# A change to a kernel

A Trainium2 kernel in Tile. Each change is traced through the code before it is run; then its result is given, and at the end why.

## The inputs

From the reference program:

~~~python
kernel_name = 'mk_cond_resid_d2_seqx_r4_6ac99e'
_drawn_inputs = setup_inputs
def setup_inputs(seed: int=0):
    np.random.seed(seed)
    _w = jnp.asarray
    def _rec_inputs():
        import jax
        import jax.numpy as jnp
        _rk = jax.random.key(seed)
        x = -0.000125 + 0.9999 * jax.random.normal(jax.random.fold_in(_rk, 1), (16, 256, 256), jnp.float32)
        _lenS = 256 - jax.random.randint(jax.random.fold_in(_rk, 7), (16,), 0, max(1, 256 // 4) + 1, jnp.int32)
        _lenS2 = 256 - jax.random.randint(jax.random.fold_in(_rk, 8), (16,), 0, max(1, 256 // 4) + 1, jnp.int32)
        cond_1024 = jax.random.uniform(jax.random.fold_in(_rk, 11), (16, 256), jnp.float32, 0.0, 0.999927)
        return (x, cond_1024)
    x, cond_1024 = _rec_inputs()
    def _L0_cond_setup():
        import jax, jax.numpy as jnp
        import numpy as np
        DT = 0.001
        key = jax.random.key(seed)
        k1, k2 = jax.random.split(key)
        inputs = jax.random.normal(k1, (16, 512, 256), dtype=jnp.float32)
        initial_state = jax.random.uniform(k2, (16, 256), dtype=jnp.float32)
        return {'inputs': inputs, 'initial_state': initial_state}
    _L0_cond_all = _L0_cond_setup()
    _L0_cond_in = {k: v for k, v in _L0_cond_all.items() if k in ()}
    del _L0_cond_all
    def _L1_cond_setup():
        import jax, jax.numpy as jnp
        import numpy as np
        D, HS, HE, E, K = (256, 512, 256, 8, 2)
        B, T = (4, 256)
        N_SHARED = 1
        key = jax.random.key(seed)
        ks = jax.random.split(key, 9)
        g = lambda k, shape, s: jax.random.normal(k, shape, jnp.float32) * s
        return {'x': g(ks[0], (B, T, D), 1.0), 't_emb': g(ks[1], (B, D), 1.0), 'router_W': g(ks[2], (2 * D, E), 0.01), 'router_bias': jnp.zeros((E,), jnp.float32), 'w1': g(ks[3], (D, HS), 0.02), 'w3': g(ks[4], (D, HS), 0.02), 'w2': g(ks[5], (HS, D), 0.02), 'W1e': g(ks[6], (E, D, HE), 0.02), 'W2e': g(ks[7], (E, HE, D), 0.02)}
    _L1_cond_all = _L1_cond_setup()
    _L1_cond_in = {k: v for k, v in _L1_cond_all.items() if k in ('router_W', 'router_bias', 'w1', 'w3', 'w2', 'W1e', 'W2e')}
    del _L1_cond_all
    return {'x': x, 'cond_1024': cond_1024, 'L1_cond_router_W': _L1_cond_in['router_W'], 'L1_cond_router_bias': _L1_cond_in['router_bias'], 'L1_cond_w1': _L1_cond_in['w1'], 'L1_cond_w3': _L1_cond_in['w3'], 'L1_cond_w2': _L1_cond_in['w2'], 'L1_cond_W1e': _L1_cond_in['W1e'], 'L1_cond_W2e': _L1_cond_in['W2e']}
def setup_inputs(seed=0):
    import zlib
    import numpy as np
    out = dict(_drawn_inputs(seed))
    spreads = {'L1_cond_router_bias': (0.0, 0.646)}
    factors = {'L1_cond_router_W': 5.024, 'L1_cond_W1e': 4.891, 'L1_cond_W2e': 4.037}
    for name, (base, spread) in spreads.items():
        noise = np.random.default_rng([zlib.crc32(name.encode()), seed]).standard_normal(out[name].shape)
        drawn = base * np.exp(spread * noise) if base else spread * noise
        out[name] = jnp.asarray(drawn.astype(out[name].dtype))
    for name, factor in factors.items():
        out[name] = (out[name] * factor).astype(out[name].dtype)
    return out
~~~

## The kernel

This version passes the check below. Lines that stand in the diff are not repeated here, as marked.

~~~python
from contextlib import ExitStack
import numpy as np
import concourse.bass as bass
import concourse.tile as tile
from concourse import mybir
from concourse.ap import dram_disjoint_views
from concourse.bass import ts
from concourse.masks import make_identity
from concourse._compat import with_exitstack
F32 = mybir.dt.float32
BF16 = mybir.dt.bfloat16
I32 = mybir.dt.int32
AF = mybir.ActivationFunctionType
ALU = mybir.AluOpType
AX = mybir.AxisListType
PSUM = bass.MemoryType.PSUM
DRAM = bass.MemoryType.DRAM
PE = mybir.EngineType.PE
SP = mybir.EngineType.SP
ACT = mybir.EngineType.Activation
DT = 0.001
SPIKE = float(np.float32(1.0) / np.float32(DT))
THIRD = float(np.float32(1.0) / np.float32(3.0))
BIG = 3.0e38
LOWEST = -87.0
P = 128
# ... lines 27 to 33 stand in the diff
    tc: tile.TileContext,
    x: bass.AP,
    cond: bass.AP,
    router_w: bass.AP,
    router_b: bass.AP,
    w1: bass.AP,
    w3: bass.AP,
    w2: bass.AP,
    w1e: bass.AP,
    w2e: bass.AP,
    out: bass.AP,
):
    nc = tc.nc
    B, T, D = x.shape
    HS = w1.shape[1]
    E, _, HE = w1e.shape
    NT = B * T
    KD = D // P
    KH = HE // P
# ... lines 53 to 64 stand in the diff
    tmp = ctx.enter_context(tc.tile_pool(name="tmp", bufs=1))
    rt = ctx.enter_context(tc.tile_pool(name="rt", bufs=2))
# ... lines 67 to 87 stand in the diff
    nc.scalar.dma_start(out=rw_n, in_=router_w.rearrange("(k p) e -> p k e", p=P))
    rb = const.tile([P, E], F32)
    nc.scalar.dma_start(out=rb, in_=router_b.partition_broadcast(P))
    w1_sb = const.tile([P, KD, HS], F32)
# ... lines 92 to 107 stand in the diff
            nc.sync.dma_start(
                out=we_v[:, es, KD + k], in_=w2e[es, ts(k, P), :].rearrange("e p d -> p e d")
# ... lines 110 to 116 stand in the diff
    region = const.tile([P, J, E], F32)
# ... lines 118 to 129 stand in the diff
    nc.gpsimd.memset(before_b, 1.0)
    nc.gpsimd.affine_select(
        out=before_b,
        in_=before_b,
        compare_op=ALU.is_gt,
        fill=0.0,
        base=0,
        pattern=[[1, P]],
        channel_multiplier=-1,
# ... lines 139 to 236 stand in the diff
                nc.tensor.matmul(
                    pl[ts(j, 32), :],
                    lhsT=rw[:, k, :],
                    rhs=x1[:, k, ts(j, P)],
# ... lines 241 to 286 stand in the diff
            nc.tensor.matmul(
                pr[:, d:, :], lhsT=ones_b, rhs=hot[:, : J - d, :], start=False, stop=False
            )
        nc.tensor.matmul(
            pr,
            lhsT=ones_b,
            rhs=counts_b[i % 2][:, None, :].to_broadcast([P, J, E]),
            start=False,
            stop=True,
# ... lines 296 to 394 stand in the diff
    nc.vector.tensor_tensor(ends_i, pcnt, region[:, 0, :], ALU.add)
    FITS = "made on the chip from counts that add up to the number of rows"
    for e in range(E):
        eng, dma = ((SP, nc.sync), (ACT, nc.scalar))[e % 2]
        end = nc.values_load(
            ends_i[0:1, e : e + 1],
            engines=[eng],
            min_val=e * REGION,
# ... lines 403 to 409 stand in the diff
    nblk = const.tile([P, E], F32)
    nc.vector.tensor_copy(nblk, nblk_i)
    ends = const.tile([P, E], F32)
    nc.vector.tensor_tensor_scan(ends, keep[:, 1 : E + 1], nblk, 0.0, ALU.mult, ALU.add)
    past = const.tile([P, E], F32)
    nc.vector.tensor_scalar(past, ends, bidx, None, ALU.is_le)
    which = const.tile([P, 1], F32)
    nc.vector.tensor_reduce(which, past, AX.X, ALU.add)
    nc.vector.tensor_tensor(past, past, nblk, ALU.mult)
    first = const.tile([P, 1], F32)
    nc.vector.tensor_reduce(first, past, AX.X, ALU.add)
    nc.vector.tensor_tensor(first, bidx, first, ALU.subtract)
    nc.vector.tensor_scalar(first, first, float(P), None, ALU.mult)
    table_f = const.tile([P, 2], F32)
# ... lines 424 to 457 stand in the diff
        pt = p_t.tile([P, KD, P], F32, tag="pt", name=f"p{name}")
        for k in range(KD):
            nc.tensor.transpose(pt[:, k, :], src[:, ts(k, P)], ident)
        t = blk.tile([P, KD, P], F32, tag=tag, name=name)
# ... lines 462 to 468 stand in the diff
            engines=[PE],
            min_val=0,
            max_val=(E - 1) * EW,
            skip_runtime_bounds_check_because=FITS,
        )
        block[b]["off"] = off
        xt = block[b].pop("xt")
        ph = p_h.tile([P, HE], F32, tag="ph", name=f"phe_{b}")
        for k in range(KD):
            nc.tensor.matmul(
                ph,
                lhsT=xt[:, k, :],
                rhs=we[:, bass.ds(off + k * HE, HE)],
                start=(k == 0),
                stop=(k == KD - 1),
            )
        hb = blk.tile([P, HE], F32, tag="hb", name=f"hb_{b}")
        nc.scalar.activation(hb, ph, AF.Gelu)
        block[b]["hb"] = hb
    def turn_h(b):
        block[b]["ht"] = turn(block[b].pop("hb"), f"hbt_{b}", "hbt", nc.vector.tensor_copy)
    def down(b):
        off, ht = block[b]["off"], block[b].pop("ht")
        py = p_acc.tile([P, D], F32, tag="acc", name=f"py_{b}")
        for k in range(KH):
            nc.tensor.matmul(
                py,
                lhsT=ht[:, k, :],
                rhs=we[:, bass.ds(off + KD * HE + k * D, D)],
# ... lines 498 to 508 stand in the diff
        if b + AHEAD < NBLK:
            load_block(b + AHEAD)
        if b < NBLK:
            turn_x(b)
        if 0 <= b - 3 < NBLK:
            down(b - 3)
        if 0 <= b - 2 < NBLK:
# ... lines 516 to 558 stand in the diff
    "x",
    "cond_1024",
    "L1_cond_router_W",
    "L1_cond_router_bias",
    "L1_cond_w1",
    "L1_cond_w3",
    "L1_cond_w2",
    "L1_cond_W1e",
    "L1_cond_W2e",
]
def kernel(**inputs):
    import concourse.bacc as _bacc
    import concourse.tile as _tile
    from concourse.bass_utils import run_bass_kernel_spmd as _run
    nc = _bacc.Bacc("TRN2", target_bir_lowering=False, num_devices=1)
    arrays, args = {}, []
    for name in _INS:
        a = np.ascontiguousarray(inputs[name])
        arrays[f"in_{name}_dram"] = a
        args.append(
            nc.dram_tensor(
                f"in_{name}_dram", a.shape, mybir.dt.from_np(a.dtype), kind="ExternalInput"
            ).ap()
        )
    args.append(
        nc.dram_tensor("out_0_dram", inputs["x"].shape, F32, kind="ExternalOutput").ap()
    )
    with _tile.TileContext(nc) as tc:
        kernel_body(tc, *args)
    r = _run(nc, [arrays], core_ids=[0])
    return r.results[0]["out_0_dram"]
~~~

## The check

Each version is built for the chip and then run in the instruction-level simulator with its race detector on. The run must end, and the outputs must be finite and agree with the reference within bounds. A version can fail by a data race, a semaphore race, a deadlock, NaN or inf, wrong values, a read of memory that it has not written, or a refusal by the build. The simulator fills memory that was never written with NaN and refuses most reads of bytes that still belong to an earlier tile. Tile gives a tile its slot at its first write; tiles of one tag take their slots in the order in which the code first writes them, while other ready work may be reordered; a deadlock over slots is found when the kernel is built. The race detector takes semaphore waits and drains, with what follows from them, as order. Queue order serves between TensorE's matmuls and transposes, except in the row-tile case below; on another engine it does not order a compute instruction's write after an earlier compute instruction's read, whatever the distance. It also counts as data races, when nothing orders them, two engines on one PSUM bank and 32-partition quadrant, reads included; two matmuls from different row tiles of one tiling mode into one bank and quadrant; and two Pool instructions in which different Q7 cores both read or both write the same 16 partitions, the cores being counted from each operand's start partition. A wait on an engine's compute instruction covers its earlier compute instructions. Most reads of SBUF or PSUM bytes last written under another tensor's name are refused, padding included.

## Change 1, to the kernel above

~~~diff
--- before.py
+++ after.py
@@ -27,7 +27,6 @@
 N = 512
 SEG = 16
 TOPK = 2
-EARLY = 5
 @with_exitstack
 def kernel_body(
     ctx: ExitStack,
@@ -53,12 +52,14 @@
     KS = HS // P
     NB = N // T
     J = N // P
+    G = KD * NB
     NCHUNK = NT // N
+    NTT = NT // P
     NSEG = T // SEG
     NBLK = NT * TOPK // P + E - 1
     REGION = NT + P
-    SPARE = (E - 1) * P
     EW = KD * HE + KH * D
+    ROW = D + 2
     const = ctx.enter_context(tc.tile_pool(name="const", bufs=1))
     xin = ctx.enter_context(tc.tile_pool(name="xin", bufs=2))
     prep = ctx.enter_context(tc.tile_pool(name="prep", bufs=2))
@@ -67,21 +68,26 @@
     keepp = ctx.enter_context(tc.tile_pool(name="keepp", bufs=NCHUNK))
     hid = ctx.enter_context(tc.tile_pool(name="hid", bufs=2))
     blk = ctx.enter_context(tc.tile_pool(name="blk", bufs=3))
-    gat = ctx.enter_context(tc.tile_pool(name="gat", bufs=12))
+    back = ctx.enter_context(tc.tile_pool(name="back", bufs=2))
     dram = ctx.enter_context(tc.tile_pool(name="dram", bufs=1, space=DRAM))
-    p_h = ctx.enter_context(tc.tile_pool(name="p_h", bufs=4, space=PSUM))
-    p_t = ctx.enter_context(tc.tile_pool(name="p_t", bufs=2, space=PSUM))
+    p_h = ctx.enter_context(tc.tile_pool(name="p_h", bufs=3, space=PSUM))
+    p_t = ctx.enter_context(tc.tile_pool(name="p_t", bufs=3, space=PSUM))
     p_acc = ctx.enter_context(tc.tile_pool(name="p_acc", bufs=2, space=PSUM))
     xf = x.rearrange("b t d -> (b t) d")
     of = out.rearrange("b t d -> (b t) d")
-    xs = dram.tile([E * REGION + SPARE, D], F32, name="xs")
-    ys = dram.tile([NBLK * P, D], F32, name="ys")
-    xs_w = dram_disjoint_views(xs, NT * TOPK // P + E + 1)
-    def load_x(i):
+    xs = dram.tile([E * REGION + P, ROW], F32, name="xs")
+    ys = dram.tile([NT * TOPK + P, D], F32, name="ys")
+    NPAIR = NT * TOPK // P
+    xs_w = dram_disjoint_views(xs, NPAIR + E + 1)
+    ys_w = dram_disjoint_views(ys, NBLK)
+    def load_x(i, pieces=1):
         xn = xin.tile([P, J, D], F32, tag="xn", name=f"xn_{i}")
-        nc.sync.dma_start(out=xn, in_=xf[ts(i, N), :].rearrange("(j p) d -> p j d", p=P))
+        src = xf[ts(i, N), :].rearrange("(j p) d -> p j d", p=P)
+        for h in range(pieces):
+            js = ts(h, J // pieces)
+            (nc.sync, nc.scalar)[h % 2].dma_start(out=xn[:, js], in_=src[:, js])
         return xn
-    xns = {0: load_x(0)}
+    xns = {0: load_x(0, 2)}
     cond_n = const.tile([B, D], F32)
     nc.scalar.dma_start(out=cond_n, in_=cond)
     rw_n = const.tile([P, 2 * KD, E], F32)
@@ -92,16 +98,15 @@
     w3_sb = const.tile([P, KD, HS], F32)
     w2_sb = const.tile([P, KS, D], F32)
     nc.sync.dma_start(out=w1_sb, in_=w1.rearrange("(k p) h -> p k h", p=P))
-    nc.scalar.dma_start(out=w3_sb, in_=w3.rearrange("(k p) h -> p k h", p=P))
+    nc.sync.dma_start(out=w3_sb, in_=w3.rearrange("(k p) h -> p k h", p=P))
+    xns[1] = load_x(1)
     nc.sync.dma_start(out=w2_sb, in_=w2.rearrange("(s p) d -> p s d", p=P))
-    xns[1] = load_x(1)
     we = const.tile([P, E * EW], F32)
     we_v = we.rearrange("p (e k h) -> p e k h", e=E, h=HE)
-    half = E // 2
-    for g in range(2):
-        es = ts(g, half)
+    def load_experts(g):
+        es = ts(g, 2)
         for k in range(KD):
-            nc.scalar.dma_start(
+            nc.sync.dma_start(
                 out=we_v[:, es, k], in_=w1e[es, ts(k, P), :].rearrange("e p h -> p e h")
             )
         for k in range(KH):
@@ -110,7 +115,7 @@
             )
     ident = const.tile([P, P], F32)
     make_identity(nc, ident)
-    keep = const.tile([P, KD * NB * T], F32)
+    keep = const.tile([P, KD * N], F32)
     nc.gpsimd.memset(keep, 1.0)
     nc.gpsimd.memset(keep.rearrange("p (s q) -> p s q", q=SEG)[:, :, 0:1], 0.0)
     order = const.tile([P, J, E], F32)
@@ -118,12 +123,6 @@
     for e in range(E):
         nc.gpsimd.memset(order[:, :, e : e + 1], float(E - e))
         nc.gpsimd.memset(region[:, :, e : e + 1], float(e * REGION))
-    zero = const.tile([P, D], F32)
-    nc.gpsimd.memset(zero, 0.0)
-    nc.sync.dma_start(
-        out=xs_w[NT * TOPK // P + E][E * REGION :, :].rearrange("(s p) d -> p s d", p=P),
-        in_=zero[:, None, :].to_broadcast([P, E - 1, D]),
-    )
     ones_b = const.tile([P, P], BF16)
     nc.gpsimd.memset(ones_b, 1.0)
     before_b = const.tile([P, P], BF16)
@@ -139,98 +138,150 @@
     )
     bidx_i = const.tile([P, 1], I32)
     nc.gpsimd.iota(bidx_i, pattern=[[0, 1]], base=0, channel_multiplier=1)
+    twice_i = const.tile([P, NTT + 1], I32)
+    nc.gpsimd.iota(twice_i[:, :NTT], pattern=[[2 * P, NTT]], base=0, channel_multiplier=2)
+    nc.gpsimd.iota(twice_i[:, NTT:], pattern=[[0, 1]], base=NT * TOPK, channel_multiplier=1)
+    zero = const.tile([P, ROW], F32)
+    nc.gpsimd.memset(zero, 0.0)
+    nc.gpsimd.tensor_copy(zero[:, D : D + 1], twice_i[:, NTT:])
+    nc.gpsimd.dma_start(out=xs_w[NPAIR + E][E * REGION :, :], in_=zero)
     bidx = const.tile([P, 1], F32)
-    nc.vector.tensor_copy(bidx, bidx_i)
     rw = const.tile([P, 2 * KD, 32], F32)
     nc.vector.memset(rw, 0.0)
-    nc.vector.tensor_copy(rw[:, :, :E], rw_n)
-    cond_t = const.tile([P, KD, B], F32)
-    for k in range(KD):
-        pc = p_t.tile([P, B], F32, tag="pt", name=f"pc_{k}")
-        nc.tensor.transpose(pc, cond_n[:, ts(k, P)], ident[:B, :B])
-        nc.vector.tensor_copy(cond_t[:, k, :], pc)
-    cond_v = cond_t.rearrange("p k (i b) -> p k i b", b=NB)
-    rc = const.tile([P, NCHUNK], F32)
-    prc = p_t.tile([P, NCHUNK], F32, tag="pt", name="prc")
-    for j in range(J):
-        for k in range(KD):
-            nc.tensor.matmul(
-                prc[ts(j, 32), :],
-                lhsT=rw[:, KD + k, :],
-                rhs=cond_v[:, k, :, j * P // T],
-                start=(k == 0),
-                stop=(k == KD - 1),
-            )
-    nc.vector.tensor_copy(rc, prc)
-    counts = const.tile([P, E], F32)
-    nc.vector.memset(counts, 0.0)
     counts_b = [const.tile([P, E], BF16, name=f"counts_b{i}") for i in range(2)]
     nc.vector.memset(counts_b[0], 0.0)
-    NTT = NT // P
     chosen = [const.tile([P, NTT, E], F32, name=f"chosen{q}") for q in range(TOPK)]
-    row_f = [const.tile([P, NTT], F32, name=f"row_f{q}") for q in range(TOPK)]
-    x1s, x1ts, gates = {}, {}, {}
-    shared_done = set()
-    def prepare(i):
+    sig = const.tile([P, NTT, E], F32)
+    x1s, x1ts = {}, {}
+    for i in range(NCHUNK):
+        x1ts[i] = keepp.tile([P, J, ROW], F32, tag="x1t", name=f"x1t_{i}")
+        nc.gpsimd.tensor_copy(x1ts[i][:, :, D], twice_i[:, ts(i, J)])
+    cond_t = const.tile([P, KD, B], F32)
+    rc = const.tile([P, NCHUNK], F32)
+    def turn_cond():
+        for k in range(KD):
+            pc = p_t.tile([P, B], F32, tag="pt", name=f"pc_{k}")
+            nc.tensor.transpose(pc, cond_n[:, ts(k, P)], ident[:B, :B])
+            nc.vector.tensor_copy(cond_t[:, k, :], pc)
+    def cond_logits():
+        nc.vector.tensor_copy(rw[:, :, :E], rw_n)
+        cond_v = cond_t.rearrange("p k (i b) -> p k i b", b=NB)
+        prc = p_t.tile([P, NCHUNK], F32, tag="pt", name="prc")
+        for j in range(J):
+            for k in range(KD):
+                nc.tensor.matmul(
+                    prc[ts(j, 32), :],
+                    lhsT=rw[:, KD + k, :],
+                    rhs=cond_v[:, k, :, j * P // T],
+                    start=(k == 0),
+                    stop=(k == KD - 1),
+                )
+        nc.vector.tensor_copy(rc, prc)
+    def elementwise(i, parts):
         xn = xns.pop(i)
         xt = prep.tile([P, KD, N], F32, tag="xt", name=f"xt_{i}")
-        rates = tmp.tile([P, KD * N], F32, tag="ta", name=f"rates_{i}")
+        rates = tmp.tile([P, KD, N], F32, tag="rates", name=f"rates_{i}")
         for k in range(KD):
             pt = p_t.tile([P, N], F32, tag="pt", name=f"pt_{i}_{k}")
             for j in range(J):
                 nc.tensor.transpose(pt[:, ts(j, P)], xn[:, j, ts(k, P)], ident)
+            nc.scalar.activation(rates[:, k, :], pt, AF.Relu, scale=DT)
             nc.scalar.copy(xt[:, k, :], pt)
         if i + 2 < NCHUNK:
             xns[i + 2] = load_x(i + 2)
-        xt2 = xt.rearrange("p k n -> p (k n)")
-        G = KD * NB
-        nc.vector.tensor_scalar(rates, xt2, 0.0, DT, ALU.max, ALU.mult)
-        yield
-        seg = tmp.tile([P, KD * N], F32, tag="tb", name=f"seg_{i}")
-        nc.vector.tensor_tensor_scan(seg, keep, rates, 0.0, ALU.mult, ALU.add)
-        seg_v = seg.rearrange("p (g s q) -> p g s q", g=G, q=SEG)
-        tot = tmp.tile([P, G, NSEG], F32, tag="tot", name=f"tot_{i}")
-        nc.vector.memset(tot[:, :, 0:1], 0.0)
-        nc.vector.tensor_copy(tot[:, :, 1:NSEG], seg_v[:, :, : NSEG - 1, SEG - 1])
-        base = tmp.tile([P, G * NSEG], F32, tag="base", name=f"base_{i}")
-        nc.vector.tensor_tensor_scan(
-            base, keep[:, : G * NSEG], tot.rearrange("p g s -> p (g s)"), 0.0, ALU.mult, ALU.add
-        )
-        cs = tmp.tile([P, KD * N], F32, tag="ta", name=f"cs_{i}")
-        nc.vector.tensor_tensor(
-            cs.rearrange("p (s q) -> p s q", q=SEG),
-            seg.rearrange("p (s q) -> p s q", q=SEG),
-            base[:, :, None].to_broadcast([P, G * NSEG, SEG]),
-            ALU.add,
-        )
+        yield
+        groups = [range(a, a + parts) for a in range(0, KD, parts)]
+        def cut(t, ks):
+            return t[:, ks[0] : ks[-1] + 1]
+        seg = tmp.tile([P, KD, N], F32, tag="tb", name=f"seg_{i}")
+        tot = tmp.tile([P, KD, NB, NSEG], F32, tag="tot", name=f"tot_{i}")
+        base = tmp.tile([P, KD, NB * NSEG], F32, tag="base", name=f"base_{i}")
+        cs = tmp.tile([P, KD, N], F32, tag="ta", name=f"cs_{i}")
+        nc.vector.memset(tot[:, :, :, 0:1], 0.0)
+        for ks in groups:
+            n = len(ks) * N
+            nc.vector.tensor_tensor_scan(
+                cut(seg, ks).rearrange("p k n -> p (k n)"),
+                keep[:, :n],
+                cut(rates, ks).rearrange("p k n -> p (k n)"),
+                0.0,
+                ALU.mult,
+                ALU.add,
+            )
+            if ks is groups[0]:
+                yield
+            g = len(ks) * NB
+            nc.vector.tensor_copy(
+                cut(tot, ks).rearrange("p k b s -> p (k b) s")[:, :, 1:],
+                cut(seg, ks).rearrange("p k (b s q) -> p (k b) s q", b=NB, q=SEG)[
+                    :, :, : NSEG - 1, SEG - 1
+                ],
+            )
+            nc.vector.tensor_tensor_scan(
+                cut(base, ks).rearrange("p k s -> p (k s)"),
+                keep[:, : g * NSEG],
+                cut(tot, ks).rearrange("p k b s -> p (k b s)"),
+                0.0,
+                ALU.mult,
+                ALU.add,
+            )
+            nc.vector.tensor_tensor(
+                cut(cs, ks).rearrange("p k (s q) -> p (k s) q", q=SEG),
+                cut(seg, ks).rearrange("p k (s q) -> p (k s) q", q=SEG),
+                cut(base, ks)
+                .rearrange("p k s -> p (k s)")[:, :, None]
+                .to_broadcast([P, g * NSEG, SEG]),
+                ALU.add,
+            )
         yield
         c = tmp.tile([P, KD, NB, T + 1], F32, tag="tb", name=f"c_{i}")
+        ri = tmp.tile([P, KD, NB, T + 1], I32, tag="tc", name=f"ri_{i}")
         cb = cond_t[:, :, ts(i, NB)]
         nc.vector.tensor_copy(c[:, :, :, 0], cb)
-        nc.vector.tensor_tensor(
-            c[:, :, :, 1:],
-            cs.rearrange("p (k b t) -> p k b t", k=KD, b=NB),
-            cb[:, :, :, None].to_broadcast([P, KD, NB, T]),
-            ALU.add,
-        )
-        cf = c.rearrange("p k b t -> p (k b t)")
-        ri = tmp.tile([P, G * (T + 1)], I32, tag="tc", name=f"ri_{i}")
-        nc.vector.tensor_copy(ri, cf)
-        up = tmp.tile([P, G * (T + 1)], F32, tag="ta", name=f"up_{i}")
-        nc.vector.tensor_tensor(up, ri, cf, ALU.is_gt)
-        yield
-        fl = tmp.tile([P, G, T + 1], F32, tag="tb", name=f"fl_{i}")
-        nc.vector.tensor_tensor(fl.rearrange("p g t -> p (g t)"), ri, up, ALU.subtract)
-        sp = tmp.tile([P, KD * N], F32, tag="ta", name=f"sp_{i}")
-        nc.vector.tensor_tensor(
-            sp.rearrange("p (g t) -> p g t", g=G), fl[:, :, 1:], fl[:, :, :T], ALU.subtract
-        )
-        x1 = keepp.tile([P, KD, N], F32, tag="x1", name=f"x1_{i}", bufs=5)
-        nc.vector.scalar_tensor_tensor(
-            x1.rearrange("p k n -> p (k n)"), sp, SPIKE, xt2, ALU.mult, ALU.add
-        )
+        for ks in groups:
+            for k in ks:
+                for b in range(NB):
+                    nc.scalar.activation(
+                        c[:, k, b, 1:], cs[:, k, ts(b, T)], AF.Identity, bias=cb[:, k, b : b + 1]
+                    )
+            nc.scalar.copy(cut(ri, ks), cut(c, ks))
+        yield
+        up = tmp.tile([P, KD, NB, T + 1], F32, tag="ta", name=f"up_{i}")
+        fl = tmp.tile([P, KD, NB, T + 1], F32, tag="tb", name=f"fl_{i}")
+        sp = tmp.tile([P, KD, N], F32, tag="ta", name=f"sp_{i}")
+        x1 = keepp.tile([P, KD, N], F32, tag="x1", name=f"x1_{i}", bufs=6)
+        def flat(t, ks):
+            return cut(t, ks).rearrange("p k b t -> p (k b t)")
+        for ks in groups:
+            nc.vector.tensor_tensor(flat(up, ks), flat(ri, ks), flat(c, ks), ALU.is_gt)
+            nc.vector.tensor_tensor(flat(fl, ks), flat(ri, ks), flat(up, ks), ALU.subtract)
+            if ks is groups[0]:
+                yield
+            f = cut(fl, ks).rearrange("p k b t -> p (k b) t")
+            nc.vector.tensor_tensor(
+                cut(sp, ks).rearrange("p k (b t) -> p (k b) t", b=NB),
+                f[:, :, 1:],
+                f[:, :, :T],
+                ALU.subtract,
+            )
+            if ks is groups[0]:
+                yield
+            nc.vector.scalar_tensor_tensor(
+                cut(x1, ks).rearrange("p k n -> p (k n)"),
+                cut(sp, ks).rearrange("p k n -> p (k n)"),
+                SPIKE,
+                cut(xt, ks).rearrange("p k n -> p (k n)"),
+                ALU.mult,
+                ALU.add,
+            )
         x1s[i] = x1
         yield
+    def route(i):
+        x1, x1t = x1s[i], x1ts[i]
+        def small(tag, shape=(P, J, E), dt=F32):
+            return rt.tile(list(shape), dt, tag=tag, name=f"{tag}_{i}")
+        def wide(a):
+            return a[:, :, None].to_broadcast([P, J, E])
         pl = p_t.tile([P, P], F32, tag="pt", name=f"pl_{i}")
         for k in range(KD):
             for j in range(J):
@@ -241,46 +292,37 @@
                     start=(k == 0),
                     stop=(k == KD - 1),
                 )
-        lt = rt.tile([P, P], F32, tag="lt", name=f"lt_{i}")
+        yield
+        lt = small("lt", (P, P))
         nc.vector.tensor_scalar(lt, pl, rc[:, i : i + 1], LOWEST, ALU.add, ALU.max)
-        x1t = keepp.tile([P, J, D], F32, tag="x1t", name=f"x1t_{i}")
-        for h in range(J // 2):
-            px = p_t.tile([P, 2, D], F32, tag="pt", name=f"px_{i}_{h}")
-            for q in range(2):
-                for k in range(KD):
-                    nc.tensor.transpose(px[:, q, ts(k, P)], x1[:, k, ts(2 * h + q, P)], ident)
-            nc.scalar.copy(x1t[:, ts(h, 2), :], px)
-        x1ts[i] = x1t
+        yield
         pn = p_t.tile([P, J, 32], F32, tag="pt", name=f"pn_{i}")
         nc.tensor.transpose(pn.rearrange("p j e -> p (j e)"), lt, ident)
-        yield
-        def small(tag, shape=(P, J, E), dt=F32):
-            return rt.tile(list(shape), dt, tag=tag, name=f"{tag}_{i}")
-        def wide(a):
-            return a[:, :, None].to_broadcast([P, J, E])
-        s = small("s")
-        nc.scalar.activation(s, pn[:, :, :E], AF.Exp, scale=-1.0)
-        nc.vector.tensor_scalar(s, s, 1.0, None, ALU.add)
-        nc.vector.reciprocal(s, s)
+        s = sig[:, ts(i, J), :]
+        ex = small("ex")
+        nc.scalar.activation(ex, pn[:, :, :E], AF.Exp, scale=-1.0)
+        yield
+        nc.vector.tensor_scalar(ex, ex, 1.0, None, ALU.add)
+        nc.vector.reciprocal(s, ex)
         sel = small("sel")
         nc.vector.tensor_tensor(sel, s, rb[:, None, :].to_broadcast([P, J, E]), ALU.add)
-        def first_best(sc, tag):
-            best = small(f"best{tag}", (P, J))
+        def first_best(sc, q, key_at):
+            best = small(f"best{q}", (P, J))
             nc.vector.tensor_reduce(best, sc, AX.X, ALU.max)
-            key = small(f"key{tag}")
+            key = small(f"key{q}")
             nc.vector.tensor_tensor(key, sc, wide(best), ALU.is_equal)
             nc.vector.tensor_tensor(key, key, order, ALU.mult)
-            nc.vector.tensor_reduce(best, key, AX.X, ALU.max)
-            hot = chosen[tag][:, ts(i, J), :]
-            nc.vector.tensor_tensor(hot, key, wide(best), ALU.is_equal)
+            nc.vector.tensor_reduce(key_at, key, AX.X, ALU.max)
+            hot = chosen[q][:, ts(i, J), :]
+            nc.vector.tensor_tensor(hot, key, wide(key_at), ALU.is_equal)
             return hot
-        hots = [first_best(sel, 0)]
+        hots = [first_best(sel, 0, x1t[:, :, D + 1])]
         sel2 = small("sel2")
         nc.vector.scalar_tensor_tensor(sel2, hots[0], -BIG, sel, ALU.mult, ALU.add)
-        yield
-        hots.append(first_best(sel2, 1))
+        hots.append(first_best(sel2, 1, small("second", (P, J))))
         hot = small("hot", dt=BF16)
         nc.vector.tensor_tensor(hot, hots[0], hots[1], ALU.add)
+        yield
         pr = p_t.tile([P, J, E], F32, tag="pt", name=f"pr_{i}")
         nc.tensor.matmul(pr, lhsT=before_b, rhs=hot, start=True, stop=False)
         for d in range(1, J):
@@ -296,99 +338,124 @@
         )
         seen = small("seen", (P, E))
         nc.vector.tensor_reduce(seen, hot.rearrange("p j e -> p e j"), AX.X, ALU.add)
-        nc.vector.tensor_tensor(counts, counts, seen, ALU.add)
-        nc.vector.tensor_copy(counts_b[(i + 1) % 2], counts)
+        nc.vector.tensor_tensor(counts_b[(i + 1) % 2], counts_b[i % 2], seen, ALU.add)
+        yield
+        for h in range(J // 2):
+            px = p_t.tile([P, 2, D], F32, tag="pt", name=f"px_{i}_{h}")
+            for q in range(2):
+                for k in range(KD):
+                    nc.tensor.transpose(px[:, q, ts(k, P)], x1[:, k, ts(2 * h + q, P)], ident)
+            nc.scalar.copy(x1t[:, ts(h, 2), :D], px)
+        yield
         row = small("row")
         nc.vector.tensor_tensor(row, pr, region, ALU.add)
-        ri2 = small("rowi", (P, TOPK * J), I32)
+        mine = small("mine", (P, TOPK, J, E))
+        at = small("at", (P, TOPK, J))
         for q in range(TOPK):
-            mine = small(f"mine{q}")
-            nc.vector.tensor_tensor(mine, row, hots[q], ALU.mult)
-            nc.vector.tensor_reduce(row_f[q][:, ts(i, J)], mine, AX.X, ALU.add)
-            nc.vector.tensor_copy(ri2[:, ts(q, J)], row_f[q][:, ts(i, J)])
+            nc.vector.tensor_tensor(mine[:, q], row, hots[q], ALU.mult)
+        nc.vector.tensor_reduce(at, mine, AX.X, ALU.add)
+        at_i = small("at_i", (P, TOPK, J), I32)
+        nc.vector.tensor_copy(at_i, at)
+        yield
         for j in range(J):
             for q in range(TOPK):
                 nc.gpsimd.indirect_dma_start(
                     out=xs_w[(i * J + j) * TOPK + q][:, :],
-                    out_offset=bass.IndirectOffsetOnAxis(
-                        ap=ri2[:, q * J + j : q * J + j + 1], axis=0
-                    ),
+                    out_offset=bass.IndirectOffsetOnAxis(ap=at_i[:, q, j : j + 1], axis=0),
                     in_=x1t[:, j, :],
                     in_offset=None,
                 )
         yield
-        gq = keepp.tile([P, TOPK, J], F32, tag="gq", name=f"gq_{i}")
-        for q in range(TOPK):
-            pick = small(f"pick{q}")
-            nc.vector.tensor_tensor(pick, s, hots[q], ALU.mult)
-            nc.vector.tensor_reduce(gq[:, q, :], pick, AX.X, ALU.add)
-        den = small("den", (P, J))
-        nc.vector.tensor_tensor(den, gq[:, 0, :], gq[:, 1, :], ALU.add)
-        ok = small("ok", (P, J))
-        nc.vector.tensor_scalar(ok, den, 1e-9, None, ALU.is_gt)
-        nc.vector.tensor_scalar(den, den, 1e-9, None, ALU.add)
-        nc.vector.reciprocal(den, den)
-        nc.vector.tensor_tensor(den, den, ok, ALU.mult)
-        nc.vector.tensor_scalar(ok, ok, -0.5, 0.5, ALU.mult, ALU.add)
-        for q in range(TOPK):
-            nc.vector.tensor_tensor(gq[:, q, :], gq[:, q, :], den, ALU.mult)
-            nc.vector.tensor_tensor(gq[:, q, :], gq[:, q, :], ok, ALU.add)
-        nc.vector.tensor_scalar(gq, gq, THIRD, None, ALU.mult)
-        gates[i] = gq
-        yield
-    def shared_hidden(i, u, ht):
+    def shared_units(i):
+        ht = hid.tile([P, KS, N], F32, tag="ht", name=f"hs_{i}")
         x1 = x1s[i]
-        ps = []
-        for w in (w1_sb, w3_sb):
-            ph = p_h.tile([P, N], F32, tag="ph", name=f"ph_{i}_{u}_{len(ps)}")
-            for k in range(KD):
-                nc.tensor.matmul(
-                    ph, lhsT=w[:, k, ts(u, P)], rhs=x1[:, k, :], start=(k == 0), stop=(k == KD - 1)
-                )
-            ps.append(ph)
-        act = hid.tile([P, N], F32, tag="act", name=f"as_{i}_{u}")
-        nc.scalar.activation(act, ps[0], AF.Silu)
-        nc.vector.tensor_tensor(ht[:, u, :], act, ps[1], ALU.mult)
-    def shared_out(i, ht, h):
-        pa = p_acc.tile([P, 2, D], F32, tag="acc", name=f"pa_{i}_{h}")
-        for q in range(2):
-            for s in range(KS):
-                nc.tensor.matmul(
-                    pa[:, q, :],
-                    lhsT=ht[:, s, ts(2 * h + q, P)],
-                    rhs=w2_sb[:, s, :],
-                    start=(s == 0),
-                    stop=(s == KS - 1),
-                )
-        bs = x1ts[i][:, ts(h, 2), :]
-        nc.vector.scalar_tensor_tensor(bs, pa, THIRD, bs, ALU.mult, ALU.add)
-    def shared(i, between):
-        ht = hid.tile([P, KS, N], F32, tag="ht", name=f"hs_{i}")
         for u in range(KS):
-            shared_hidden(i, u, ht)
-            between()
-            between()
+            ps = []
+            for w in (w1_sb, w3_sb):
+                ph = p_h.tile([P, N], F32, tag="ph", name=f"ph_{i}_{u}_{len(ps)}")
+                for k in range(KD):
+                    nc.tensor.matmul(
+                        ph,
+                        lhsT=w[:, k, ts(u, P)],
+                        rhs=x1[:, k, :],
+                        start=(k == 0),
+                        stop=(k == KD - 1),
+                    )
+                ps.append(ph)
+            act = hid.tile([P, N], F32, tag="act", name=f"as_{i}_{u}")
+            nc.scalar.activation(act, ps[0], AF.Silu)
+            nc.vector.tensor_tensor(ht[:, u, :], act, ps[1], ALU.mult)
+            yield
         for h in range(J // 2):
-            shared_out(i, ht, h)
-            if h == J // 2 - 1:
-                shared_done.add(i)
-            between()
-    pending = []
-    for i in range(NCHUNK):
-        pending.append(prepare(i))
-    def advance():
-        while pending:
-            try:
-                next(pending[0])
-                return
-            except StopIteration:
-                pending.pop(0)
-    while 0 not in x1s:
-        advance()
-    for i in range(EARLY):
-        shared(i, advance)
-    while pending:
-        advance()
+            pa = p_acc.tile([P, 2, D], F32, tag="acc", name=f"pa_{i}_{h}")
+            for q in range(2):
+                for s in range(KS):
+                    nc.tensor.matmul(
+                        pa[:, q, :],
+                        lhsT=ht[:, s, ts(2 * h + q, P)],
+                        rhs=w2_sb[:, s, :],
+                        start=(s == 0),
+                        stop=(s == KS - 1),
+                    )
+            bs = x1ts[i][:, ts(h, 2), :D]
+            nc.vector.scalar_tensor_tensor(bs, pa, THIRD, bs, ALU.mult, ALU.add)
+            parts_done(i, h)
+            yield
+    done = {(i, h): 0 for i in range(NCHUNK) for h in range(J // 2)}
+    def parts_done(i, h):
+        done[i, h] += 1
+        if i == NCHUNK - 1:
+            halves = [h] if done[i, h] == 2 else []
+        else:
+            halves = range(J // 2) if all(done[i, g] == 2 for g in range(J // 2)) else []
+        if halves:
+            js = slice(2 * halves[0], 2 * halves[-1] + 2)
+            nc.sync.dma_start(
+                out=of[ts(i, N), :].rearrange("(j p) d -> p j d", p=P)[:, js],
+                in_=x1ts[i][:, js, :D],
+            )
+    def all_shared():
+        for i in range(NCHUNK):
+            yield from shared_units(i)
+    shared = all_shared()
+    def unit(n=1):
+        for _ in range(n):
+            next(shared, None)
+    el = elementwise(0, 1)
+    turn_cond()
+    next(el)
+    cond_logits()
+    for _ in el:
+        pass
+    el = elementwise(1, KD)
+    next(el)
+    for i in range(1, NCHUNK + 1):
+        ro = route(i - 1)
+        if i > NCHUNK - 1:
+            el = iter(())
+        nxt = elementwise(i + 1, KD) if i + 1 < NCHUNK else iter(())
+        next(ro)
+        next(el, None)
+        unit()
+        next(ro)
+        next(el, None)
+        next(ro)
+        next(el, None)
+        next(ro)
+        unit()
+        next(ro)
+        next(el, None)
+        next(ro)
+        next(nxt, None)
+        unit(1 + (i % 2))
+        next(ro)
+        next(el, None)
+        next(ro)
+        next(el, None)
+        if 1 <= i <= E // 2:
+            load_experts(i - 1)
+        el = nxt
+    nc.vector.tensor_copy(bidx, bidx_i)
     pcnt = p_t.tile([P, E], F32, tag="pt", name="pcnt")
     nc.tensor.matmul(pcnt, lhsT=ones_b, rhs=counts_b[NCHUNK % 2], start=True, stop=True)
     ends_i = const.tile([P, E], I32)
@@ -403,7 +470,7 @@
             max_val=e * REGION + NT,
             skip_runtime_bounds_check_because=FITS,
         )
-        dma.dma_start(out=xs_w[NT * TOPK // P + e][bass.ds(end, P), :], in_=zero)
+        dma.dma_start(out=xs_w[NPAIR + e][bass.ds(end, P), :], in_=zero)
     nblk_i = const.tile([P, E], I32)
     nc.vector.tensor_scalar(nblk_i, pcnt, float(P - 1), None, ALU.add)
     nc.vector.tensor_scalar(nblk_i, nblk_i, 7, None, ALU.arith_shift_right)
@@ -424,34 +491,28 @@
     nc.vector.scalar_tensor_tensor(
         table_f[:, 0:1], which, float(REGION), first, ALU.mult, ALU.add
     )
+    nc.vector.tensor_scalar(table_f[:, 0:1], table_f[:, 0:1], float(E * REGION), None, ALU.min)
     nc.vector.tensor_scalar(table_f[:, 1:2], which, float(E - 1), float(EW), ALU.min, ALU.mult)
     table = const.tile([P, 2], I32)
     nc.vector.tensor_copy(table, table_f)
-    move = const.tile([P, E], F32)
-    nc.vector.tensor_tensor(move, ends, nblk, ALU.subtract)
-    nc.vector.scalar_tensor_tensor(move, move, float(P), region[:, 0, :], ALU.mult, ALU.subtract)
-    rows = []
-    for q in range(TOPK):
-        by = const.tile([P, NTT, E], F32, name=f"by{q}")
-        nc.vector.tensor_tensor(
-            by, chosen[q], move[:, None, :].to_broadcast([P, NTT, E]), ALU.mult
-        )
-        at = const.tile([P, NTT], F32, name=f"at{q}")
-        nc.vector.tensor_reduce(at, by, AX.X, ALU.add)
-        nc.vector.tensor_tensor(at, at, row_f[q], ALU.add)
-        at_i = const.tile([P, NTT], I32, name=f"at_i{q}")
-        nc.vector.tensor_copy(at_i, at)
-        rows.append(at_i)
+    diag = const.tile([P, P], BF16)
+    nc.vector.tensor_scalar(which, which, -1.0, float(E), ALU.mult, ALU.add)
+    nc.vector.tensor_scalar(diag, ident, which, None, ALU.mult)
+    pcode = p_t.tile([P, NBLK], F32, tag="pt", name="pcode")
+    nc.tensor.matmul(pcode, lhsT=ones_b, rhs=diag[:, :NBLK], start=True, stop=True)
+    code = const.tile([P, NBLK], F32)
+    nc.vector.tensor_copy(code, pcode)
+    unit(1)
     block = {}
     def load_block(b):
         row = nc.values_load(
             table[b : b + 1, 0:1],
             engines=[SP],
             min_val=0,
-            max_val=E * REGION + SPARE - P,
+            max_val=E * REGION,
             skip_runtime_bounds_check_because=FITS,
         )
-        xb = blk.tile([P, D], F32, tag="xb", name=f"xb_{b}", bufs=6)
+        xb = blk.tile([P, ROW], F32, tag="xb", name=f"xb_{b}", bufs=6)
         nc.sync.dma_start(out=xb, in_=xs[bass.ds(row, P), :])
         block[b] = {"xb": xb}
     def turn(src, name, tag, copy):
@@ -462,7 +523,13 @@
         copy(t, pt)
         return t
     def turn_x(b):
-        block[b]["xt"] = turn(block[b].pop("xb"), f"xbt_{b}", "xbt", nc.vector.tensor_copy)
+        xb = block[b].pop("xb")
+        block[b]["xt"] = turn(xb, f"xbt_{b}", "xbt", nc.vector.tensor_copy)
+        to = blk.tile([P, 1], I32, tag="to", name=f"to_{b}", bufs=8)
+        nc.vector.scalar_tensor_tensor(
+            to, xb[:, D + 1 :], code[:, b : b + 1], xb[:, D : D + 1], ALU.is_equal, ALU.add
+        )
+        block[b]["to"] = to
     def up(b):
         off = nc.values_load(
             table[b : b + 1, 1:2],
@@ -498,11 +565,37 @@
                 start=(k == 0),
                 stop=(k == KH - 1),
             )
-        yb = blk.tile([P, D], F32, tag="yb", name=f"yb_{b}")
+        yb = blk.tile([P, D], F32, tag="yb", name=f"yb_{b}", bufs=4)
         nc.scalar.copy(yb, py)
-        nc.sync.dma_start(out=ys[ts(b, P), :], in_=yb)
+        nc.gpsimd.indirect_dma_start(
+            out=ys_w[b][:, :],
+            out_offset=bass.IndirectOffsetOnAxis(ap=block[b]["to"][:, 0:1], axis=0),
+            in_=yb,
+            in_offset=None,
+        )
         del block[b]
-    AHEAD = 4
+    gates = const.tile([P, TOPK, NTT], F32)
+    def make_gates():
+        for q in range(TOPK):
+            nc.vector.tensor_tensor(chosen[q], sig, chosen[q], ALU.mult)
+            nc.vector.tensor_reduce(gates[:, q, :], chosen[q], AX.X, ALU.add)
+            yield
+        den = const.tile([P, NTT], F32, name="den")
+        nc.vector.tensor_tensor(den, gates[:, 0, :], gates[:, 1, :], ALU.add)
+        ok = const.tile([P, NTT], F32, name="ok")
+        nc.vector.tensor_scalar(ok, den, 1e-9, None, ALU.is_gt)
+        nc.vector.tensor_scalar(den, den, 1e-9, None, ALU.add)
+        nc.vector.reciprocal(den, den)
+        nc.vector.tensor_tensor(den, den, ok, ALU.mult)
+        nc.vector.tensor_scalar(ok, ok, -0.5, 0.5, ALU.mult, ALU.add)
+        yield
+        for q in range(TOPK):
+            nc.vector.tensor_tensor(gates[:, q, :], gates[:, q, :], den, ALU.mult)
+            nc.vector.tensor_tensor(gates[:, q, :], gates[:, q, :], ok, ALU.add)
+        nc.vector.tensor_scalar(gates, gates, THIRD, None, ALU.mult)
+        yield
+    AHEAD = 5
+    gating = make_gates()
     for b in range(AHEAD):
         load_block(b)
     for b in range(NBLK + 3):
@@ -516,43 +609,34 @@
             turn_h(b - 2)
         if 0 <= b - 1 < NBLK:
             up(b - 1)
-    got = {}
-    def fetch(t):
-        for q in range(TOPK):
-            yg = gat.tile([P, D], F32, tag="yg", name=f"yg_{t}_{q}")
-            nc.gpsimd.indirect_dma_start(
-                out=yg,
-                out_offset=None,
-                in_=ys[:, :],
-                in_offset=bass.IndirectOffsetOnAxis(
-                    ap=rows[q][:, t : t + 1], axis=0
-                ),
-            )
-            got[t, q] = yg
-    def add(t):
-        i, j = divmod(t, J)
-        bs = x1ts[i][:, j, :]
-        for q in range(TOPK):
-            nc.vector.scalar_tensor_tensor(
-                bs, got.pop((t, q)), gates[i][:, q, j : j + 1], bs, ALU.mult, ALU.add
-            )
-        if j == J - 1:
-            assert i in shared_done
-            nc.sync.dma_start(
-                out=of[ts(i, N), :].rearrange("(j p) d -> p j d", p=P), in_=x1ts[i]
-            )
+        if b >= 8:
+            next(gating, None)
     def combine():
-        for t in range(NT // P):
-            fetch(t)
-            if t >= 4:
-                add(t - 4)
+        for i in range(NCHUNK):
+            yc = back.tile([P, J, TOPK, D], F32, tag="yc", name=f"yc_{i}")
+            (nc.sync, nc.scalar)[i % 2].dma_start(
+                out=yc,
+                in_=ys[ts(i, N * TOPK), :].rearrange("(j p q) d -> p j q d", p=P, q=TOPK),
+            )
             yield
-        for t in range(NT // P - 4, NT // P):
-            add(t)
-        yield
+            for h in range(J // 2):
+                for j in range(2 * h, 2 * h + 2):
+                    bs = x1ts[i][:, j, :D]
+                    for q in range(TOPK):
+                        nc.vector.scalar_tensor_tensor(
+                            bs,
+                            yc[:, j, TOPK - 1 - q, :],
+                            gates[:, q, i * J + j : i * J + j + 1],
+                            bs,
+                            ALU.mult,
+                            ALU.add,
+                        )
+                parts_done(i, h)
+                yield
     comb = combine()
-    for i in range(EARLY, NCHUNK):
-        shared(i, lambda: next(comb, None))
+    for _ in shared:
+        next(comb, None)
+        next(comb, None)
     for _ in comb:
         pass
 _INS = [
~~~

### Trace

1. The diff in order.
 - Constants: `EARLY` and `SPARE` go; `G`, `NTT`, `ROW = D + 2` come.
 - Pools: `gat` becomes `back`; `p_h` and `p_t` are 3 banks each, `p_acc` 2.
 - DRAM: `xs` is [E*REGION+P, 258], `ys` is [NT*TOPK+P, 256]; views `xs_w` and `ys_w` (NBLK).
 - Loads: `load_x` in pieces, w3 on sync, `load_experts(g)` by pairs; `keep` shared by all scans.
 - `zero` has ROW columns, column D being `twice_i[:, NTT:]`; `x1t` gains token and key columns.
 - `elementwise`, `route` and `shared_units` replace `prepare` and `shared`; `x1` has 6 slots, `x1t` 8.
 - `table_f` is clamped to E*REGION; `diag`, `pcode`, `code` are new; `turn_x` makes `to`; `down` scatters into `ys`.
 - `make_gates` and `combine` are rewritten; the output goes through `parts_done`.

2. Numbers: NT=4096, N=512, J=4, KD=2, KS=4, NB=2, NCHUNK=8, NTT=32, NBLK=71, REGION=4224, ROW=258, NPAIR=64. PSUM: 3+3+2 = 8 banks. The largest `pt` tile is [P,512] fp32 or [P,2,256], one bank each. It fits.

3. SBUF in bytes per partition. x1 24576, x1t 33024, w1/w3/w2 12288, we 32768, keep 4096, xin 8192, prep 8192. tmp: rates 4096, ta/tb/tc 4128 each, tot and base 512, so 16992. hid 20480. blk: xb 6336, xbt/hb/hbt 9216, yb 4096, to 256, so 19904. back 16384. Sum 196896. The small const tiles add about 8900 and rt about 3600, giving about 209400. The Trainium skill (SBUF) puts the usable size near 208 KiB, 212992. It fits by about 3.5 KiB.

4. Do the generators run dry or too early? `route` yields 8 times (pl, lt, ex, hot, pr, px, at_i, scatters) and the driver calls `next(ro)` 8 times. `elementwise` with KD groups of one yields 7 times: after transposes, first scan, cs, ri, first fl, first sp, x1. The driver gives one `next(nxt)` and six `next(el)`. Hence `x1s[i]` exists before `route(i)`.

5. Does a shared unit write `x1t` before `px` does? Iteration 1 runs 4 units, the hidden units of chunk 0. Unit 5, the first output part, runs in iteration 2, after `nc.scalar.copy(x1t[:, ts(h, 2), :D], px)` and chunk 0's scatters. Chunk 1's output parts are units 11 and 12; 7 units are traced after iteration 2 and 11 after iteration 3, while `route(1)` ends in iteration 2. Later chunks lag more. x1_6 takes the slot of x1_0 in iteration 6, when 18 units are traced. No slot cycle.

6. Row metadata. `x1ts[i][:, :, D]` is twice the token number, from a pattern step of 256 per tile and 2 per partition. `key_at` writes E−e of the first choice into column D+1, since `order` holds E−e and a reduce takes the largest. Both columns precede the scatter. All values are below 2^24, exact in fp32. Both route scatters carry all 258 columns, so loads of `xb` read written bytes. Region tails get 128 rows of `zero`, and the fallback rows start at E*REGION=33792, which end exactly at 33920, the height of `xs`.

7. Count arithmetic in bf16: `counts_b` holds per-partition counts, at most 32 for an expert (NTT tiles, one choice each), exact. `diag` holds 0 to 8, exact. `pcode` sums one non-zero per column, so `code[:, b]` = E − which[b] on every partition.

8. `to` for real rows: `is_equal` gives 1 where the stored key equals E−which, so the first choice lands at 2t+1 and the second at 2t. `combine` reads `yc[:, j, TOPK - 1 - q, :]`: q=0 takes slot 1. The order agrees. Every row 0..8191 is written once, and the reads use `ys` itself, the parent of the views.

9. `to` for padding rows inside a live expert's last block: column D is 8192+m, with m the partition of `zero` written at end+m. Column D+1 is 0 while code is 1..8, so no match; the target is 8192+m ≤ 8319. In bounds of 8320 rows.

10. `to` for blocks past the last live one. `past` counts experts with `ends <= bidx`; for b at or beyond the total, which=8. Then `nc.vector.tensor_scalar(table_f[:, 0:1], ..., float(E * REGION), None, ALU.min)` gives row 33792, the `zero` rows, with column D = 8192+p and column D+1 = 0. Is there a match here? `nc.vector.tensor_scalar(which, which, -1.0, float(E), ALU.mult, ALU.add)` gives −8+8 = 0. So code is 0, equal to the stored 0, and `is_equal` yields 1. The target is 8193+p: p=0 gives 8193, p=127 gives 8320. `ys` has NT*TOPK+P = 8320 rows, last index 8319. The scatter in `down` has no bound argument and names a row past `ys`.

11. Does such a block exist? Live blocks are the sum of ceil(c_e/128), with the c_e adding to 8192: 64 plus padding/128. Reaching all 71 needs padding of exactly 896 over 8 experts, an average of 112 out of at most 127. With drawn inputs that is very unlikely, so at least one of the last blocks has which=8. `down` runs for every b below NBLK, so it is met late in the expert loop.

12. Overlap in the spare rows: padding from different blocks targets the same 8192+m rows through `ys_w[b]`, views declared disjoint. `yb` has 4 slots, so scatter b ends before the copy of b+4; blocks fewer than 4 apart are not ordered by that. Experts with a single block can be neighbours, so real unordered writes to the same DRAM rows are possible, depending on counts and on whether the detector resolves scattered rows. The tail blocks overlap one another too if more than one exists. The Trainium skill (DMA) says nothing orders DMAs across the engines.

13. Gates: `make_gates` takes 4 steps from b=8 and ends long before `combine`. It overwrites `chosen` after the last `route`. `sig` keeps every chunk. This closes.

14. Weighing. The out-of-bounds row 8320 follows from values alone on any schedule, given one unused block. The spare-row write race is real but depends on counts and on the detector seeing runtime indices. The forecast is an access out of bounds in the scatter of the first unused block, with the race as the runner-up.

Verdict before the run: it reads memory that it has not written, or goes out of bounds (chance of passing: 12 in 100).

### Result

The version failed with a data race.

~~~text
RaceCondition: Single-core race (core 0)
WRITE(ys_94) without proper synchronization with prior op WRITE(ys_94) that updates DMASW2_49 to 208, but this WRITE only waited on DMASW2_49 >= 192. Both are SDMA packets (numbered per (queue, engine) ring, over the whole run, in the order their producers registered them): prior is packet #98 on SWDGE queue 0 (qPoolDynamic) engine 0; current is packet #99 on SWDGE queue 0 (qPoolDynamic) engine 1: different SDMA engines of one queue, and nothing but a waited semaphore orders packets across engines. Remedy: wait the earlier DMA's semaphore before issuing the later one, or keep every packet of o [cut]
Prior Instruction I-2847 :  PL DMACopy wait:S[Activation_49]>=186 out=[dt.float32@ys_94_set:[[256, 8320], [1, 256]]] in=[dt.float32@yb_33_2843_set:[[256, 128], [1, 256]], dt.int32@to_33_2739_set:[[1, 128], [1, 1]], R[Pool_last_index_2845]] queue=qPoolDynamic mode=Copy oob_is_err=True cce_op=AluOpType.bypass single_packet=False ant_dge_precooked=False  update:S[DMASW2_49]+=16
Current Instruction I-2880 :  PL DMACopy wait:S[Activation_49]>=188 out=[dt.float32@ys_94_set:[[256, 8320], [1, 256]]] in=[dt.float32@yb_34_2876_set:[[256, 128], [1, 256]], dt.int32@to_34_2772_set:[[1, 128], [1, 1]], R[Pool_last_index_2878]] queue=qPoolDynamic mode=Copy oob_is_err=True cce_op=AluOpType.bypass single_packet=False ant_dge_precooked=False  update:S[DMASW3_49]+=16
~~~

## Trying a fix

Step 12 found it: blocks 33 and 34 (yb_33, yb_34) likely both send padding to rows 8192+m of ys_94, while I-2880 waited for DMASW2_49 >= 192, not I-2847's 208. Each block needs its own spare rows; step 10's false key match needs an unmatched key.

~~~diff
--- before.py
+++ after.py
@@ -77,5 +77,5 @@
     of = out.rearrange("b t d -> (b t) d")
     xs = dram.tile([E * REGION + P, ROW], F32, name="xs")
-    ys = dram.tile([NT * TOPK + P, D], F32, name="ys")
+    ys = dram.tile([NT * TOPK + NBLK * P, D], F32, name="ys")
     NPAIR = NT * TOPK // P
     xs_w = dram_disjoint_views(xs, NPAIR + E + 1)
@@ -145,4 +145,5 @@
     nc.gpsimd.memset(zero, 0.0)
     nc.gpsimd.tensor_copy(zero[:, D : D + 1], twice_i[:, NTT:])
+    nc.gpsimd.memset(zero[:, D + 1 :], -1.0)
     nc.gpsimd.dma_start(out=xs_w[NPAIR + E][E * REGION :, :], in_=zero)
     bidx = const.tile([P, 1], F32)
@@ -527,7 +528,12 @@
         block[b]["xt"] = turn(xb, f"xbt_{b}", "xbt", nc.vector.tensor_copy)
         to = blk.tile([P, 1], I32, tag="to", name=f"to_{b}", bufs=8)
+        spare = blk.tile([P, 1], F32, tag="spare", name=f"spare_{b}")
+        nc.vector.tensor_scalar(
+            spare, xb[:, D : D + 1], float(NT * TOPK - 1), float(b * P), ALU.is_gt, ALU.mult
+        )
         nc.vector.scalar_tensor_tensor(
-            to, xb[:, D + 1 :], code[:, b : b + 1], xb[:, D : D + 1], ALU.is_equal, ALU.add
-        )
+            spare, xb[:, D + 1 :], code[:, b : b + 1], spare, ALU.is_equal, ALU.add
+        )
+        nc.vector.tensor_tensor(to, spare, xb[:, D : D + 1], ALU.add)
         block[b]["to"] = to
     def up(b):
~~~

Padding of block b now goes to 8192 + 128b + m, at most 17279 in 17280 rows, so no two blocks share a row. Real rows carry at most 8190 and keep their targets. Key -1 never meets a code of 0 to 8, so unused blocks stay in bounds. The new tile has three small slots within the spare SBUF, used by Vector alone. What remains is a fault in the late code that the race hid. Chance of passing: 80 in 100.

The patched version passed the check.

The pass confirms the race gone with each block's padding rows apart; it was not run on a chip. It cures: `float(b * P)` spaces the targets, and scatters fewer than four blocks apart still do not wait for each other. Rows of its own for each block are one remedy; making the later scatter wait on the earlier one's semaphore, as the message proposes, would remove this race too. It costs two more Vector instructions per block and `ys` of 17280 rows instead of 8320. The key of -1.0 against row 8320 was not tested alone. No other printed place needs mending.

## Why change 1 failed

The deciding rule is in the message and in the Trainium skill's DMA page: across SDMA engines only a waited semaphore orders writes. Before the change `nc.sync.dma_start(out=ys[ts(b, P), :], in_=yb)` gave each block, padding included, its own rows. For this race only the checker objects: `combine` reads rows 0 to 8191, so either writer's data in a spare row is never read.

The trace in hindsight. Step 12 held the real cause but hedged it ("depending on counts and on whether the detector resolves scattered rows"). Step 14 then ranked the out-of-bounds row first, as following "on any schedule".

That ignored order in the block loop: an unused block comes after all live blocks, while live blocks with padding come throughout. Step 12's own tail blocks share rows whenever two exist, but step 11 required only one, and that one comes first. `ys_w[b]` together with the shared base 8192 showed before the run that any two padded blocks fewer than four apart overlap unordered; an expert of three or fewer blocks with padding, behind another expert with padding, is enough.

Step 10's arithmetic stands, and the message shows `oob_is_err=True`, but no run showed that fault. The patched version removes it: the key -1.0 matches no code.

Step 3's listed terms add to 196896; its const and rt estimates were not itemised. The yield and call counts in step 4, the unit totals per iteration in step 5 and the block count in step 11 recount correctly. Two details do not. In step 4, `elementwise(i, KD)` makes one group of KD, since `range(0, KD, parts)` has a single start; the 7 yields stand. In step 5, 18 units are traced when iteration 6 begins, but x1_6 is first written in the last `next(el, None)` of that iteration, when 21 are; that there is no slot cycle still holds.

To carry over. When scatters are declared disjoint, check the destinations of padding rows as well as real ones: dump rows shared by several in-flight scatters are an unordered write even if nobody reads them. Rank it against other faults by which block meets it first.
